# Dense-batch products with swapped matmul operands, a plane sum on the Vector engine and a PE transpose back, with the step schedule moved to match

A Trainium2 kernel in raw Bass, reviewed for correctness before it was run.

## The reference

~~~python
import numpy as np
import jax
import jax.numpy as jnp
def _softmax(x, axis=-1):
    return jax.nn.softmax(x, axis=axis)
def _gelu(x):
    return jax.nn.gelu(x, approximate=True)
def _silu(x):
    return jax.nn.silu(x)
def _sigmoid(x):
    return jax.nn.sigmoid(x)
def _layernorm(x, axis=-1, eps=1e-05):
    m = jnp.mean(x, axis=axis, keepdims=True)
    v = jnp.var(x, axis=axis, keepdims=True)
    return (x - m) / jnp.sqrt(v + eps)
def _scatter_add(tgt, idx, src, axis=0):
    return tgt.at[idx].add(src)
def _segment_sum(src, seg, n):
    return jax.ops.segment_sum(src, seg, n)
kernel_name = 'mk_gnn_preln_d1_gnn_r8_93fdd7'
def setup_inputs(seed: int=0):
    np.random.seed(seed)
    _w = jnp.asarray
    def _rec_inputs():
        import jax
        import jax.numpy as jnp
        _gk = jax.random.key(seed)
        x = -0.000202 + 1 * jax.random.normal(jax.random.fold_in(_gk, 1), (6250, 128), jnp.float32)
        _s = jax.random.randint(jax.random.fold_in(_gk, 2), (100000,), 0, 6250, jnp.int32)
        _d = jax.random.randint(jax.random.fold_in(_gk, 3), (100000,), 0, 6250, jnp.int32)
        _loop = jnp.arange(6250, dtype=jnp.int32)
        src = jnp.concatenate([_s, _d, _loop])
        dst = jnp.concatenate([_d, _s, _loop])
        _o = jnp.argsort(dst, stable=True)
        src = src[_o]
        dst = dst[_o]
        edge_type_3 = jax.random.randint(jax.random.fold_in(_gk, 12), (206250,), 0, 3, jnp.int32)
        node_type_3 = jax.random.randint(jax.random.fold_in(_gk, 13), (6250,), 0, 3, jnp.int32)
        return (x, src, dst, edge_type_3, node_type_3)
    x, src, dst, edge_type_3, node_type_3 = _rec_inputs()
    def _L0_gnn_setup():
        import jax, jax.numpy as jnp
        import numpy as np
        N_NODES = 6250
        N_EDGES = 100000
        D = 128
        T = 3
        NODE_IN = D + T * D
        key = jax.random.key(seed)
        ks = jax.random.split(key, 8)
        scale = 0.05
        return {'node_feature': jax.random.normal(ks[0], (N_NODES, D), jnp.float32), 'W_e': jax.random.normal(ks[1], (T, D, D), jnp.float32) * scale, 'b_e': jnp.zeros((T, D), jnp.float32), 'W_n': jax.random.normal(ks[2], (T, D, NODE_IN), jnp.float32) * scale, 'b_n': jnp.zeros((T, D), jnp.float32), 'edge_src': jax.random.randint(ks[3], (N_EDGES,), 0, N_NODES, jnp.int32), 'edge_dst': jax.random.randint(ks[4], (N_EDGES,), 0, N_NODES, jnp.int32), 'edge_type': jax.random.randint(ks[5], (N_EDGES,), 0, T, jnp.int32), 'node_type': jax.random.randint(ks[6], (N_NODES,), 0, T, jnp.int32)}
    _L0_gnn_all = _L0_gnn_setup()
    _L0_gnn_in = {k: v for k, v in _L0_gnn_all.items() if k in ('W_e', 'b_e', 'W_n', 'b_n')}
    del _L0_gnn_all
    return {'x': x, 'src': src, 'dst': dst, 'edge_type_3': edge_type_3, 'node_type_3': node_type_3, 'L0_gnn_W_e': _L0_gnn_in['W_e'], 'L0_gnn_b_e': _L0_gnn_in['b_e'], 'L0_gnn_W_n': _L0_gnn_in['W_n'], 'L0_gnn_b_n': _L0_gnn_in['b_n']}
def reference(x, src, dst, edge_type_3, node_type_3, L0_gnn_W_e, L0_gnn_b_e, L0_gnn_W_n, L0_gnn_b_n):
    import jax
    import jax.numpy as jnp
    def _L0_gnn_ref(node_feature, W_e, b_e, W_n, b_n, edge_src, edge_dst, edge_type, node_type):
        import jax, jax.numpy as jnp
        import numpy as np
        N_NODES = 6250
        N_EDGES = 100000
        D = 128
        T = 3
        NODE_IN = D + T * D
        N, Din = node_feature.shape
        n_types = W_e.shape[0]
        out_dim = W_e.shape[1]
        src = node_feature[edge_src]
        parts = [jax.nn.relu(node_feature)]
        for t in range(n_types):
            msg = jax.nn.relu(src @ W_e[t].T + b_e[t])
            msg = jnp.where((edge_type == t)[:, None], msg, jnp.zeros((), msg.dtype))
            parts.append(jax.ops.segment_sum(msg, edge_dst, num_segments=N))
        agg = jnp.concatenate(parts, axis=1)
        updated = jnp.zeros((N, out_dim), node_feature.dtype)
        for t in range(n_types):
            o = agg @ W_n[t].T + b_n[t]
            updated = jnp.where((node_type == t)[:, None], o, updated)
        return updated + node_feature
    h = jnp.maximum(_layernorm(x, axis=-1), 0.0)
    x = x + _L0_gnn_ref(h, L0_gnn_W_e, L0_gnn_b_e, L0_gnn_W_n, L0_gnn_b_n, src, dst, edge_type_3, node_type_3)
    return x
_drawn_inputs = setup_inputs
def setup_inputs(seed=0):
    import zlib
    import numpy as np
    out = dict(_drawn_inputs(seed))
    spreads = {'L0_gnn_b_e': (0.0, 0.1), 'L0_gnn_b_n': (0.0, 0.1)}
    factors = {}
    for name, (base, spread) in spreads.items():
        noise = np.random.default_rng([zlib.crc32(name.encode()), seed]).standard_normal(out[name].shape)
        drawn = base * np.exp(spread * noise) if base else spread * noise
        out[name] = jnp.asarray(drawn.astype(out[name].dtype))
    for name, factor in factors.items():
        out[name] = (out[name] * factor).astype(out[name].dtype)
    return out
~~~

## The kernel before

This version passed the check below.

Parts that the change does not touch are left out, as marked.

~~~python
import concourse.bass as bass
from concourse import mybir
from contextlib import ExitStack
F32 = mybir.dt.float32
I32 = mybir.dt.int32
BF16 = mybir.dt.bfloat16
F16 = mybir.dt.float16
ALU = mybir.AluOpType
ACT = mybir.ActivationFunctionType
AX_X = mybir.AxisListType.X
P = 128
T = 3
EPS = 1e-5
TPG = 4
GE = TPG * P
UN = 4
CHUNKS = (8, 24)
FAR = 1 << 20
PAD_TYPE = -8000000
BATCHES = 22
BG = 6
SLOTS = 6
OFF = (0, 3, 9, 11)
WID = (8, 8, 7, 9)
WS = 9
MID = 9
LEFT = 12
WG = 20
HB = 50
HH = HB // 2
HOTS = 3
MC = 7
SLOPE = 15.5
SLACK = 64
def build(nc, x, src, dst, etype, ntype, w_e, b_e, w_n, b_n, out):
    N, D = x.shape
    E = src.shape[0]
    NB = -(-N // P)
    NF = N // P
    NR = N - NF * P
    G = -(-E // GE)
    GF = E // GE
    ER = E - GF * GE
    GB = -(-G // P)
    TD = T * D
    ND = BATCHES * BG
    NS = G - ND
    GD = NS
    NQ = T * BATCHES
    NA = LEFT + NB * P + WG
    NP = D // P + T
    EW = GB * GE
    SB_ = -(-GD // P)
    DB = GD // P
    assert D == P and NR and ER and GF == G - 1 and GB == 4 and NB == MC * 7 and NB < HB
    assert 5 * EW <= T * NA and SLOTS >= GB and OFF[-1] + WS == WG and BG * WG <= 128 and T * HB * WS < 2048
    assert SLOPE * G * 1.0 <= N and DB >= 1
    table = nc.dram_tensor("message_table", [N, TD], F32, kind="Internal").ap()
    table_rows = table.rearrange("n (t d) -> (n t) d", t=T)
    D0, D1 = 1, NS - 4
    DENSE = [("build", k) for k in range(BG)]
    for q in range(1, NQ):
        for k in range(BG):
            DENSE += [("build", q * BG + k), ("prod", (q - 1) * MC + k)]
        DENSE.append(("prod", (q - 1) * MC + MC - 1))
    DENSE += [("prod", (NQ - 1) * MC + c) for c in range(MC)]
    def pieces(s):
        if s < D0 or s > D1:
            return []
        n, m = len(DENSE), D1 - D0 + 1
        return DENSE[n * (s - D0) // m:n * (s - D0 + 1) // m]
    PROD_STEP = {i: s for s in range(NS) for kind, i in pieces(s) if kind == "prod"}
    LAST = [PROD_STEP[q * MC + MC - 1] for q in range(NQ)]
    def done_in(g):
        if g < GD:
            return g
        return LAST[NQ - BATCHES + (g - GD) // BG] + 1
    READY = [max(done_in(g) for g in range(G) if SLOPE * g - SLACK <= (i + 1) * P - 1) for i in range(NB)]
    ORDER = sorted(range(NB), key=lambda i: (READY[i], i))
    FIN = []
    for i in ORDER:
        FIN.append(max(READY[i] + 1, FIN[-1] + 2 if FIN else 0))
    STEPS = FIN[-1] + 2
    ADD_S, ADD_D, THROUGH = [], [], []
    n = 0
    for s in range(STEPS):
        if s < NS:
            n += 1
            ADD_S.append(n)
        for q in range(NQ):
            if LAST[q] + 1 == s:
                n += BG
                ADD_D.append(n)
        THROUGH.append(n)
    def adds_of(s):
        return [q for q in range(NQ) if LAST[q] + 1 == s]
    def fin_at(s):
        return [j for j in range(NB) if FIN[j] == s]
    def split_step(m):
        t, c = divmod(m, MC)
        return c // 2 if t == 0 else PROD_STEP[(t * BATCHES - 1) * MC + c] + 1
    SPLIT = [split_step(m) for m in range(T * MC)]
    def splits_at(s):
        return [m for m in range(T * MC) if SPLIT[m] == s]
    with ExitStack() as ctx:
        def sb(name, shape, dt=F32):
            return ctx.enter_context(nc.sbuf_tensor(name, shape, dt))
        def sem(name):
            return ctx.enter_context(nc.semaphore(name))
        acc = sb("acc", [P, T, NA])
        nodes = acc[:, :, LEFT:LEFT + NB * P]
        flat = acc[:, :, :].rearrange("p t n -> p (t n)")
        mem = sb("mem", [P, NB * 3 * D // 2])
        planes = mem[:, :].bitcast(BF16).rearrange("p (h v d) -> p h v d", h=NB, v=3)
        rows = sb("rows", [P, SLOTS, TPG, D])
        def prep(a, k):
            return a[:, k * EW:(k + 1) * EW].rearrange("p (b j) -> p b j", b=GB)
        e_src, e_dst, e_typ = (prep(flat, k).bitcast(I32) for k in range(3))
        e_rel, e_ok = (prep(flat, k) for k in (3, 4))
        e_idx = rows[:, 0:GB, :, :].rearrange("p s u d -> p s (u d)")
        e_key = prep(mem, 0)
        e_jlo = mem[:, EW:2 * EW].rearrange("p (a b j) -> p a b j", a=2, b=2)
# ... lines 123 to 125 left out
        AB = HB * BG * WG
        JW = HB * sum(WID)
        JAT = [HB * sum(WID[:u]) for u in range(TPG)]
        arena = sb("arena", [P, AB + HOTS * JW // 2])
        counts = [arena[:, a * AB // 2:(a + 1) * AB // 2].bitcast(F16).rearrange("p (h c) -> p h c", h=HB)
                  for a in range(2)]
        jhot = arena[:, AB:AB + HOTS * JW // 2].bitcast(BF16).rearrange("p (a j) -> p a j", a=HOTS)
# ... lines 133 to 139 left out
        iota_l = sb("iota_l", [P, P], F16)
        ident = sb("ident", [P, P])
        lo = sb("lo", [P, GB])
        mid = sb("mid", [P, GB])
# ... lines 144 to 146 left out
        idx = sb("idx", [P, NS, TPG], I32)
        key = sb("key", [P, GD, TPG])
        jkey = sb("jkey", [P, ND, TPG])
        lkey = sb("lkey", [P, ND, TPG])
        col_s = sb("col_s", [1, -(-GD // 4) * 4], I32)
        col_d = sb("col_d", [1, BATCHES, 8], I32)
        flag = sb("flag", [1, 4], I32)
        we_raw = spare[:, 0:TD].rearrange("p (t i) -> p t i", t=T)
# ... lines 155 to 157 left out
        nt_raw = spare[:, 7 * TD:7 * TD + P].bitcast(I32)
        nt_f = spare[:, 7 * TD + P:7 * TD + 2 * P]
        iota_p = spare[:, 7 * TD + 2 * P:7 * TD + 3 * P]
        weT = sb("weT", [P, TD])
        wnT = sb("wnT", [P, NP, TD])
        be_3 = sb("be_3", [3, TD], BF16)
        bn_3 = sb("bn_3", [3, TD], BF16)
        ones = sb("ones", [3, P], BF16)
        pick = sb("pick", [3, 3])
        ntT = sb("ntT", [P, NB])
        mask = sb("mask", [P, T, NB])
        stats = sb("stats", [P, 4, 6])
        mv = sb("mv", [P, NB, 2])
        std = sb("std", [P, NB])
        rstd = sb("rstd", [P, NB])
        nbias = sb("nbias", [P, NB])
        eps = sb("eps", [P, 1])
        zero = sb("zero", [P, 1])
        work = sb("work", [P, 4 * TD + 8 * D])
        msg = work[:, 0:4 * TD].rearrange("p (s t) -> p s t", s=4)
        h = work[:, 4 * TD:4 * TD + 4 * D].rearrange("p (s d) -> p s d", s=4)
        hT = work[:, 4 * TD + 4 * D:4 * TD + 8 * D].rearrange("p (s d) -> p s d", s=4)
        st = [work[:, a * MC * D:(a + 1) * MC * D].rearrange("p (h d) -> p h d", h=MC) for a in range(2)]
        h_own = work[:, 4 * TD + 4 * D:4 * TD + 6 * D].rearrange("p (s d) -> p s d", s=2)
        hT_own = work[:, 4 * TD + 6 * D:4 * TD + 8 * D].rearrange("p (s d) -> p s d", s=2)
        xr = sb("xr", [P, 4, D])
        ps = [ctx.enter_context(nc.psum_tensor(f"ps{i}", [P, 512], F32)) for i in range(8)]
        psT = ps[0:2]
        psH = [ps[2], ps[3], ps[6], ps[7]]
        psE = ps[4:6]
        psC = ps[6]
        psS = ps[0:2]
        psB = ps[2:5]
        psQ = ps[5:7]
        psF = ps[7]
        edges_in = sem("edges_in")
        x_in = [sem(f"x_in{i}") for i in range(3)]
        we_in = sem("we_in")
        wn_in = sem("wn_in")
        bias_in = sem("bias_in")
        small_in = sem("small_in")
        zeroed = sem("zeroed")
        consts = sem("consts")
        ident_ok = sem("ident_ok")
        types_ok = sem("types_ok")
        bias_ok = sem("bias_ok")
        pads = sem("pads")
        xpad = sem("xpad")
        dv = sem("dv")
        w_t = sem("w_t")
        w_c = sem("w_c")
        stat = sem("stat")
        var_ok = sem("var_ok")
# ... lines 211 to 215 left out
        turn_t = sem("turn_t")
        turn_a = sem("turn_a")
        turn_d = sem("turn_d")
        ok_all = sem("ok_all")
        ctl_t = sem("ctl_t")
        ctl_ok = sem("ctl_ok")
        acc_zero = sem("acc_zero")
        h_ok = sem("h_ok")
        h_t = sem("h_t")
        hT_ok = sem("hT_ok")
        tab_mm = sem("tab_mm")
        tab_msg = [sem(f"tab_msg{i}") for i in range(UN)]
        tab_out = [sem(f"tab_out{i}") for i in range(UN)]
        landed = [sem(f"landed{i}") for i in range(SLOTS)]
        hot_ok = sem("hot_ok")
        grp_mm = sem("grp_mm")
        acc_add = sem("acc_add")
        m_in = [sem(f"m_in{i}") for i in range(2)]
        m_top = sem("m_top")
        m_rest = sem("m_rest")
        m_mid = sem("m_mid")
        m_low = sem("m_low")
        dhot_ok = sem("dhot_ok")
        d_build = sem("d_build")
        d_count = sem("d_count")
        d_prod = sem("d_prod")
        x_ld = [sem(f"x_ld{i}") for i in range(4)]
        o_st = [sem(f"o_st{i}") for i in range(4)]
        own_h = sem("own_h")
        own_add = sem("own_add")
        own_t = sem("own_t")
        own_st = sem("own_st")
        fin_mm = sem("fin_mm")
        fin_part = sem("fin_part")
        fin_ok = sem("fin_ok")
        fb_free = sem("fb_free")
        fb_in = sem("fb_in")
        fb_go = sem("fb_go")
        fb_land = sem("fb_land")
        fb_hot = sem("fb_hot")
        fb_mm = sem("fb_mm")
        fb_add = sem("fb_add")
        fb_iota = sem("fb_iota")
        fb_zero = sem("fb_zero")
        fb_x = sem("fb_x")
        fb_h = sem("fb_h")
        fb_xh = sem("fb_xh")
        fb_t = sem("fb_t")
        fb_hT = sem("fb_hT")
        fb_fin = sem("fb_fin")
        fb_part = sem("fb_part")
        fb_row = sem("fb_row")
        fb_out = sem("fb_out")
# ... lines 269 to 274 left out
        ROWS_OUT = [16 * len(range(s, NB, UN)) for s in range(UN)]
        SETS = "AAADDDADAD"
        EDGE_LOADS = 3 * (GB + 1) + 1
        CUTS = (0,) + CHUNKS + (NB,)
        def blk(i):
            return slice(i * D, (i + 1) * D)
        def act_has(i):
            return i % 2 == 0 or i < CHUNKS[1] - 3
        def set_sem(m):
            e = SETS[m]
            return turn_a if e == "A" else turn_d, SETS[:m + 1].count(e)
        def span_of(b, a, z):
            return max(a, b * P), min(z, (b + 1) * P)
        block = ctx.enter_context(nc.Block())
        @block.sync
# ... lines 290 to 350 left out
        def _(pool):
# ... lines 352 to 381 left out
            with pool.If(rest > 0):
                pool.wait_ge(d_prod, NQ * MC)
                pool.wait_ge(grp_mm, NS)
                pool.wait_ge(d_build, 2 * NQ * BG)
                pool.iota(fb_iw, [[1, TD]], base=1, channel_multiplier=0,
                          allow_small_or_imprecise_dtypes=True).then_inc(fb_iota, 1)
# ... lines 388 to 398 left out
        def _(pe):
            n = [0]
            def weight(a):
                if n[0] >= 2:
                    pe.wait_ge(w_c, n[0] - 1)
                pe.transpose(psT[n[0] % 2][:, 0:P], a, ident[:, :]).then_inc(w_t, 1)
                n[0] += 1
            pe.wait_ge(ident_ok, 1)
# ... lines 407 to 410 left out
            def tr(i):
                pe.wait_ge(h_ok, i + 1)
                pe.transpose(psT[i % 2][:, 0:P], h[:, i % UN, :], ident[:, :]).then_inc(h_t, 1)
            def mm(i):
                s = i % UN
# ... lines 416 to 420 left out
            def turn(m, cols):
                if m >= 2:
                    pe.wait_ge(*set_sem(m - 2))
                for u in range(TPG):
                    t = pe.transpose(psE[m % 2][:, u * P:(u + 1) * P], cols(u), ident[:, :])
                t.then_inc(turn_t, 1)
            def part(u):
                return slice(u * P, (u + 1) * P)
            pe.wait_ge(w_c, n[0])
            tr(0)
# ... lines 431 to 449 left out
            for b in range(GB):
                m = pe.matmul(psC[0:1, b * P:(b + 1) * P], lo[:, b:b + 1], ident[:, :], start=True, stop=True)
            m.then_inc(ctl_t, 1)
            pe.wait_ge(jkey_ok, 1)
# ... lines 454 to 456 left out
            pe.wait_ge(ok_all, 1)
            pe.matmul(psF[0:1, 0:P], all_ok[:, 0:1], ident[:, :], start=True, stop=True).then_inc(ctl_t, 1)
            def gathered(s):
                pe.wait_ge(landed[s % SLOTS], 16 * TPG * (s // SLOTS + 1))
                pe.wait_ge(hot_ok, s + 1)
                if s >= 2:
                    pe.wait_ge(acc_add, ADD_S[s - 2])
                to = psS[s % 2][:, 0:T * WG].rearrange("p (t w) -> p t w", t=T)
                for u in range(TPG):
                    m = pe.matmul(to[:, :, OFF[u]:OFF[u] + WS], rows[:, s % SLOTS, u, :],
                                  onehot[:, s % 4, u, :].rearrange("p (t w) -> p t w", t=T),
                                  start=(u == 0), stop=(u == TPG - 1), skip_group_check=True)
                m.then_inc(grp_mm, 1)
            def count(i):
                pe.wait_ge(dhot_ok, i + 1)
                for half in range(2):
                    m = 2 * i + half
                    if m >= 3:
                        pe.wait_ge(d_count, m - 2)
                    to = psB[m % 3][:, 0:HH * WG].rearrange("p (h w) -> p h w", w=WG)
                    for u in range(TPG):
                        a = JAT[u] + half * HH * WID[u]
                        t = pe.matmul(to[:, :, OFF[u]:OFF[u] + WID[u]], lhot[:, i % HOTS, u, 0:P],
                                      jhot[:, i % HOTS, a:a + HH * WID[u]],
                                      start=(u == 0), stop=(u == TPG - 1), skip_group_check=True)
                    t.then_inc(d_build, 1)
            def product(i):
                q, c = divmod(i, MC)
                if c == 0:
                    pe.wait_ge(d_count, 2 * BG * (q + 1))
                    if q >= 2:
                        pe.wait_ge(acc_add, ADD_D[q - 2])
                if q % BATCHES == 0:
                    pe.wait_ge(m_low, (q // BATCHES) * MC + c + 1)
                for e in range(MC):
                    for v in range(3):
                        m = pe.matmul(psQ[q % 2][:, 0:BG * WG], planes[:, c * MC + e, v, :],
                                      counts[q % 2][:, c * MC + e, :], start=(c + e + v == 0),
                                      stop=(c == MC - 1 and e == MC - 1 and v == 2))
                m.then_inc(d_prod, 1)
            def own_transpose(j):
                pe.wait_ge(own_h, j + 1)
                if j >= 1:
                    pe.wait_ge(fin_ok, j)
                pe.transpose(psF[:, TD:TD + P], h_own[:, j % 2, :], ident[:, :]).then_inc(own_t, 1)
            def finish(j):
                i = ORDER[j]
                pe.wait_ge(own_st, j + 1)
                pe.wait_ge(acc_add, THROUGH[READY[i]])
                pe.matmul(psF[:, 0:TD], ones[:, :], bn_3[:, :], start=True, stop=False)
                pe.matmul(psF[:, 0:TD], hT_own[:, j % 2, :], wnT[:, 0, :], start=False, stop=False)
                for t in range(T):
                    m = pe.matmul(psF[:, 0:TD], nodes[:, t, i * P:(i + 1) * P], wnT[:, 1 + t, :],
                                  start=False, stop=(t == T - 1))
                m.then_inc(fin_mm, 1)
            pe.wait_ge(w_c, n[0])
            pe.wait_ge(ctl_ok, 1)
            for s in range(STEPS):
                if s < NS:
                    gathered(s)
                for j in fin_at(s - 1):
                    finish(j)
                for j in fin_at(s):
                    own_transpose(j)
                for kind, i in pieces(s):
                    if kind == "build":
                        count(i)
                    else:
                        product(i)
            rest = pe.value_load(flag[0:1, 0:1], min_val=0, max_val=1)
            with pe.If(rest > 0):
                turns = pe.alloc_register("turns")
                pe.reg_mov(turns, 16 * TPG)
                with pe.Fori(0, G) as r:
                    pe.wait_ge(fb_land, pe.snap(turns, min_val=1))
                    pe.reg_add(turns, turns, 16 * TPG)
                    with pe.Fori(0, NB) as k:
                        pe.wait_ge(fb_hot, r * NB + (k + 1))
                        for u in range(TPG):
                            m = pe.matmul(psS[0][:, 0:TD], rows[:, 0, u, :], fb_one[:, u, :],
                                          start=(u == 0), stop=(u == TPG - 1))
                        m.then_inc(fb_mm, 1)
                with pe.Fori(0, NB) as i:
                    pe.wait_ge(fb_h, i + 1)
                    pe.transpose(psF[:, TD:TD + P], h_own[:, 0, :], ident[:, :]).then_inc(fb_t, 1)
                    pe.wait_ge(fb_hT, i + 1)
                    pe.matmul(psF[:, 0:TD], ones[:, :], bn_3[:, :], start=True, stop=False)
                    pe.matmul(psF[:, 0:TD], hT_own[:, 0, :], wnT[:, 0, :], start=False, stop=False)
                    for t in range(T):
                        m = pe.matmul(psF[:, 0:TD], fb_stage[:, t, :], wnT[:, 1 + t, :],
                                      start=False, stop=(t == T - 1))
                    m.then_inc(fb_fin, 1)
        @block.scalar
        def _(act):
# ... lines 551 to 586 left out
            for i in range(NB):
# ... lines 588 to 593 left out
                copy_t(i)
                if i >= 1 and act_has(i - 1):
                    relu(i - 1)
                if NB - 8 < i <= NB - 8 + SB_:
                    b = i - (NB - 8) - 1
                    a, z = span_of(b, 0, GD)
                    act.wait_ge(turn_t, b + 1)
                    act.copy(idx[:, a:z, :].rearrange("p g u -> p u g"),
# ... lines 602 to 607 left out
            for b in range(2):
                m = 2 * SB_ + 2 * b
                a, z = span_of(DB + b, GD, G)
                act.wait_ge(turn_t, m + 1)
                act.copy(jkey[:, a - GD:z - GD, :].rearrange("p g u -> p u g"),
                         psE[m % 2][:, :].rearrange("p (u g) -> p u g", u=TPG)[:, :, a - (DB + b) * P:z - (DB + b) * P]).then_inc(turn_a, 1)
            act.wait_ge(turn_t, len(SETS))
            act.wait_ge(ok_all, 1)
            act.copy(flat[:, 0:3 * EW], zero[:, 0:1].to_broadcast([P, 3 * EW])).then_inc(acc_zero, 1)
            def counted(i):
                q, k = divmod(i, BG)
                if k == 0 and q >= 2:
                    act.wait_ge(d_prod, (q - 1) * MC)
                for half in range(2):
                    m = 2 * i + half
                    act.wait_ge(d_build, m + 1)
                    act.copy(counts[q % 2][:, half * HH:(half + 1) * HH, k * WG:(k + 1) * WG],
                             psB[m % 3][:, 0:HH * WG].rearrange("p (h w) -> p h w", w=WG)).then_inc(d_count, 1)
            def split(m):
                t, c = divmod(m, MC)
                to = slice(c * MC, (c + 1) * MC)
                act.wait_ge(m_in[m % 2], 16 * sum(2 if a % MC == MC - 1 else 1 for a in range(m % 2, m + 1, 2)))
                if t >= 1:
                    act.wait_ge(d_prod, (t * BATCHES - 1) * MC + c + 1)
                act.copy(planes[:, to, 0, :], st[m % 2][:, :, :]).then_inc(m_top, 1)
                act.wait_ge(m_rest, m + 1)
                act.copy(planes[:, to, 1, :], st[m % 2][:, :, :]).then_inc(m_mid, 1)
            def own_norm(j):
                i = ORDER[j]
# ... lines 637 to 647 left out
            for s in range(STEPS):
                for j in fin_at(s):
                    own_copy(j)
                for kind, i in pieces(s):
                    if kind == "build":
                        counted(i)
                for m in splits_at(s):
# ... lines 655 to 658 left out
            with act.If(rest > 0):
                act.wait_ge(d_prod, NQ * MC)
                for a in range(4):
                    act.wait_ge(o_st[a], 16 * len(range(a, NB, 4)))
# ... lines 663 to 692 left out
        def _(dve):
# ... lines 694 to 706 left out
            dve.wait_ge(consts, 2)
            dve.tensor_scalar(ident[:, :], iota_p, iota_c[:, 0:1], None, ALU.is_equal).then_inc(ident_ok, 1)
            for k in range(3):
                link(dve.tensor_scalar(pick[:, k:k + 1], iota_c[0:3, 0:1], float(k), None, ALU.is_equal))
            def three_rows(b, to):
# ... lines 712 to 718 left out
                link(dve.scalar_tensor_tensor(out=to, in0=top[:, 1, :], scalar=pick[:, 1:2], in1=to,
                                              op0=ALU.mult, op1=ALU.add))
                return dve.scalar_tensor_tensor(out=to, in0=top[:, 2, :], scalar=pick[:, 2:3], in1=to,
                                                op0=ALU.mult, op1=ALU.add)
            dve.wait_ge(bias_in, 32)
            three_rows(0, be_3[:, :]).then_inc(bias_ok, 1)
            def sums(i):
                dve.bn_stats(stats[:, i % 4, :], xb[:, blk(i)]).then_inc(stat, 1)
            def moments(i):
                dve.wait_ge(stat, i + 1)
                return dve.bn_aggr(mv[:, i, :], stats[:, i % 4, :])
            def chunk_stats(a, b):
                sums(a)
# ... lines 732 to 762 left out
            def parts(a, u):
                return a[:, :, u * P:(u + 1) * P]
            sp_b = slice(0, SB_)
            de_b = slice(DB, GB)
            dve.wait_ge(edges_in, 16 * EDGE_LOADS)
            dve.wait_ge(consts, 8)
            link(dve.scalar_tensor_tensor(out=e_idx, in0=e_src, scalar=float(T), in1=e_typ, op0=ALU.mult, op1=ALU.add))
            dve.tensor_scalar(e_idx[:, GB - 1, :], e_idx[:, GB - 1, :], 0.0, None, ALU.max).then_inc(idx_ok, 1)
            relu(j)
            link(dve.tensor_reduce(mid[:, :], parts(e_dst, 2), AX_X, ALU.min))
            link(dve.tensor_reduce(lo[:, :], e_dst, AX_X, ALU.min))
            link(dve.scalar_tensor_tensor(out=lo[:, :], in0=mid[:, :], scalar=float(MID), in1=lo[:, :],
                                          op0=ALU.subtract, op1=ALU.min))
# ... lines 776 to 790 left out
            link(dve.scalar_tensor_tensor(out=e_key[:, sp_b, :], in0=e_typ[:, sp_b, :], scalar=float(WS),
                                          in1=e_rel[:, sp_b, :], op0=ALU.mult, op1=ALU.add))
            relu(j + 10)
            dve.scalar_tensor_tensor(out=e_key[:, sp_b, :], in0=e_key[:, sp_b, :], scalar=1.0, in1=e_ok[:, sp_b, :],
                                     op0=ALU.add, op1=ALU.mult).then_inc(key_ok, 1)
            j += 12
            while j < NB:
                relu(j)
                j += 2
            def take(to, b, m, a, z):
                dve.wait_ge(turn_t, m + 1)
                at = psE[m % 2][:, :].rearrange("p (u g) -> p u g", u=TPG)[:, :, a - b * P:z - b * P]
                return to.rearrange("p g u -> p u g"), at
            link(dve.tensor_scalar(e_hi, e_src[:, de_b, :], 7, None, ALU.arith_shift_right))
            dve.scalar_tensor_tensor(out=e_jlo[:, 1, :, :], in0=e_hi, scalar=-float(P), in1=e_src[:, de_b, :],
                                     op0=ALU.mult, op1=ALU.add)
            link(dve.scalar_tensor_tensor(out=e_th, in0=e_typ[:, de_b, :], scalar=float(HB), in1=e_hi,
                                          op0=ALU.mult, op1=ALU.add))
            for b in range(SB_):
                a, z = span_of(b, 0, GD)
                dve.tensor_copy(*take(key[:, a:z, :], b, SB_ + b, a, z)).then_inc(turn_d, 1)
            for u in range(TPG):
                m = dve.scalar_tensor_tensor(out=e_jlo[:, 0, :, u * P:(u + 1) * P], in0=parts(e_th, u),
                                             scalar=float(WID[u]), in1=parts(e_rel[:, de_b, :], u),
                                             op0=ALU.mult, op1=ALU.add)
            link(m)
            link(dve.scalar_tensor_tensor(out=e_jlo[:, 0, :, :], in0=e_jlo[:, 0, :, :], scalar=1.0,
                                          in1=e_ok[:, de_b, :], op0=ALU.add, op1=ALU.mult))
            dve.sem_inc(jkey_ok, 1)
            dve.wait_ge(small_in, 32)
            dve.tensor_copy(nt_f, nt_raw).then_inc(types_ok, 1)
            link(dve.scalar_tensor_tensor(out=e_ok, in0=e_typ, scalar=0.0, in1=e_ok, op0=ALU.is_lt, op1=ALU.max))
            dve.tensor_reduce(all_ok[:, :], e_ok.rearrange("p b j -> p (b j)"), AX_X, ALU.min).then_inc(ok_all, 1)
            dve.wait_ge(ctl_t, 1)
            dve.tensor_scalar(col_s[:, 0:GD], psC[0:1, 0:GD], float(LEFT), None, ALU.add)
            dve.tensor_scalar(col_d[:, :, 0:BG], psC[0:1, GD:G].rearrange("p (b k) -> p b k", k=BG), float(LEFT), None, ALU.add)
            for b in range(2):
                a, z = span_of(DB + b, GD, G)
                to, at = take(lkey[:, a - GD:z - GD, :], DB + b, 2 * SB_ + 2 * b + 1, a, z)
                dve.tensor_scalar(to, at, 1.0, None, ALU.add).then_inc(turn_d, 1)
            dve.wait_ge(ctl_t, 2)
            link(dve.tensor_reduce(rest_row[:, :], psF[0:1, 0:P], AX_X, ALU.min))
            dve.tensor_scalar(flag[:, 0:1], rest_row[:, :], -1.0, 1.0, ALU.mult, ALU.add).then_inc(ctl_ok, 1)
            dve.memset(flat[:, 3 * EW:5 * EW], 0.0).then_inc(acc_zero, 1)
            dve.wait_ge(w_c, T + T * NP + 1)
# ... lines 836 to 845 left out
            cols = [dve.alloc_register(f"col{k}") for k in range(4)]
            dense_cols = [dve.alloc_register(f"dense_col{k}") for k in range(8)]
            def at_col(reg):
                return bass.ds(dve.snap(reg, min_val=0, max_val=NA - WG), WG)
            def add_to(there, sums_, count):
                if count > 1:
                    dve.wait_ge(acc_add, count - 1)
                dve.tensor_tensor(there, sums_, there, ALU.add).then_inc(acc_add, 1)
            def add(s):
                if s % 4 == 0:
                    dve.load(cols, col_s[0:1, s:s + 4])
                dve.wait_ge(grp_mm, s + 1)
                add_to(acc[:, :, at_col(cols[s % 4])], psS[s % 2][:, 0:T * WG].rearrange("p (t w) -> p t w", t=T), ADD_S[s])
            def dense_hot(i):
                q, k = divmod(i, BG)
                t, b = divmod(q, BATCHES)
                g = b * BG + k
                if i >= HOTS:
                    dve.wait_ge(d_build, 2 * (i - HOTS + 1))
                for u in range(TPG):
                    w = WID[u]
                    dve.tensor_scalar(jhot[:, i % HOTS, JAT[u]:JAT[u] + HB * w], iota_j[w][:, :],
                                      float(t * HB * w), jkey[:, g, u:u + 1], ALU.add, ALU.is_equal)
                dve.tensor_tensor(lhot[:, i % HOTS, :, :], iota_l[:, :].unsqueeze(1).to_broadcast([P, TPG, P]),
                                  lkey[:, g, :].unsqueeze(2).to_broadcast([P, TPG, P]), ALU.is_equal).then_inc(dhot_ok, 1)
            def dense_add(q):
                t, b = divmod(q, BATCHES)
                dve.load(dense_cols, col_d[0:1, b, :])
                dve.wait_ge(d_prod, (q + 1) * MC)
                for k in range(BG):
                    add_to(acc[:, t, at_col(dense_cols[k])], psQ[q % 2][:, k * WG:(k + 1) * WG], ADD_D[q] - BG + k + 1)
            def plane_rests(m):
                tt, c = divmod(m, MC)
                to = slice(c * MC, (c + 1) * MC)
                dve.wait_ge(m_top, m + 1)
                dve.tensor_tensor(st[m % 2][:, :, :], st[m % 2][:, :, :], planes[:, to, 0, :], ALU.subtract).then_inc(m_rest, 1)
                dve.wait_ge(m_mid, m + 1)
                dve.tensor_tensor(planes[:, to, 2, :], st[m % 2][:, :, :], planes[:, to, 1, :], ALU.subtract).then_inc(m_low, 1)
            def own(j):
                dve.wait_ge(own_h, j + 1)
                dve.tensor_tensor(xr[:, j % 4, :], xr[:, j % 4, :], h_own[:, j % 2, :], ALU.add).then_inc(own_add, 1)
            def finish(j):
                i = ORDER[j]
                dve.wait_ge(own_add, j + 1)
                dve.wait_ge(fin_mm, j + 1)
                for t in range(T):
                    if t:
                        dve.wait_ge(fin_part, (T - 1) * j + t)
                    dve.scalar_tensor_tensor(out=xr[:, j % 4, :], in0=psF[:, t * D:(t + 1) * D], scalar=mask[:, t, i:i + 1],
                                             in1=xr[:, j % 4, :], op0=ALU.mult, op1=ALU.add).then_inc(
                                                 fin_part if t < T - 1 else fin_ok, 1)
            dve.wait_ge(tab_mm, NB)
            hot(0)
            dve.wait_ge(acc_zero, 3)
            for s in range(STEPS):
                if s + 1 < NS:
                    hot(s + 1)
                if s < NS:
                    add(s)
                for j in fin_at(s):
                    own(j)
                for j in fin_at(s - 1):
                    finish(j)
                for kind, i in pieces(s + 1):
                    if kind == "build":
                        dense_hot(i)
                for m in splits_at(s):
                    plane_rests(m)
                for q in adds_of(s):
                    dense_add(q)
            rest = dve.value_load(flag[0:1, 0:1], min_val=0, max_val=1)
            with dve.If(rest > 0):
                dve.wait_ge(fb_iota, 1)
                wide = [P, TPG, TD]
                dve.memset(flat[:, :], 0.0).then_inc(fb_zero, 1)
                dve.wait_ge(fb_zero, 1)
                def rest_group(r):
                    dve.scalar_tensor_tensor(out=fb_idx, in0=fb_raw[:, 0, :], scalar=float(T), in1=fb_raw[:, 1, :],
                                             op0=ALU.mult, op1=ALU.add)
                    dve.scalar_tensor_tensor(out=fb_key[0], in0=fb_raw[:, 2, :], scalar=float(T), in1=fb_raw[:, 1, :],
                                             op0=ALU.mult, op1=ALU.add)
                    dve.drain()
                    dve.tensor_scalar(fb_idx, fb_idx, 0, None, ALU.max)
                    dve.tensor_scalar(fb_key[0], fb_key[0], 1.0, None, ALU.add)
                    dve.drain()
                    dve.sem_inc(fb_go, 1)
                    with dve.Fori(0, NB) as k:
                        dve.tensor_tensor(fb_one, fb_iw.unsqueeze(1).to_broadcast(wide),
                                          fb_key[0].unsqueeze(2).to_broadcast(wide), ALU.is_equal).then_inc(fb_hot, 1)
                        dve.wait_ge(fb_hot, r * NB + (k + 1))
                        dve.tensor_scalar(fb_key[1], fb_key[0], float(TD), None, ALU.subtract)
                        dve.wait_ge(fb_mm, r * NB + (k + 1))
                        there = nodes[:, :, bass.ds(k * P, P)]
                        dve.tensor_tensor(there, psS[0][:, 0:TD].rearrange("p (n t) -> p t n", t=T), there,
                                          ALU.add).then_inc(fb_add, 1)
                        dve.wait_ge(fb_add, r * NB + (k + 1))
                        dve.tensor_copy(fb_key[0], fb_key[1])
# ... lines 943 to 954 left out
                with dve.Fori(0, NB) as i:
                    dve.wait_ge(fb_h, i + 1)
                    dve.tensor_tensor(xr[:, 0, :], xr[:, 0, :], h_own[:, 0, :], ALU.add).then_inc(fb_xh, 1)
                    dve.wait_ge(fb_xh, i + 1)
                    dve.wait_ge(fb_fin, i + 1)
                    for t in range(T):
                        if t:
                            dve.wait_ge(fb_part, i * (T - 1) + t)
                        dve.scalar_tensor_tensor(out=xr[:, 0, :], in0=psF[:, t * D:(t + 1) * D],
                                                 scalar=mask[:, t, bass.ds(i, 1)], in1=xr[:, 0, :],
                                                 op0=ALU.mult, op1=ALU.add).then_inc(fb_part if t < T - 1 else fb_row, 1)
_INS = ["x", "src", "dst", "edge_type_3", "node_type_3", "L0_gnn_W_e", "L0_gnn_b_e", "L0_gnn_W_n", "L0_gnn_b_n"]
def kernel(**inputs):
# ... lines 968 to 973 left out
    for name in _INS:
        a = _np.ascontiguousarray(inputs[name])
        arrays[f"in_{name}_dram"] = a
        args.append(nc.dram_tensor(f"in_{name}_dram", a.shape, _mybir.dt.from_np(a.dtype), kind="ExternalInput").ap())
    shape = _np.shape(inputs["x"])
    out = nc.dram_tensor("out_dram", shape, _mybir.dt.float32, kind="ExternalOutput").ap()
    build(nc, *args, out)
    r = _run(nc, [arrays], core_ids=[0])
    return r.results[0]["out_dram"]
~~~

## The change

The dense path multiplied three bf16 planes by a 120-column count matrix in three narrow matmuls per block. The new version makes the counts stationary and streams all three planes as one 384-column moving operand, so each block takes one matmul instead of three. The Vector engine then sums the three plane results into `slots`, and the PE transposes that sum into the free columns 384:504 of the same `psQ` bank. The existing windowed adds into `acc` read from there, and the add steps move from `LAST[q] + 1` to `LAST[q] + 3` to make room for the two new stages.

~~~diff
--- before.py
+++ after.py
@@ -73,9 +73,9 @@
     LAST = [PROD_STEP[q * MC + MC - 1] for q in range(NQ)]
     def done_in(g):
         if g < GD:
             return g
-        return LAST[NQ - BATCHES + (g - GD) // BG] + 1
+        return LAST[NQ - BATCHES + (g - GD) // BG] + 3
     READY = [max(done_in(g) for g in range(G) if SLOPE * g - SLACK <= (i + 1) * P - 1) for i in range(NB)]
     ORDER = sorted(range(NB), key=lambda i: (READY[i], i))
     FIN = []
     for i in ORDER:
@@ -87,14 +87,18 @@
         if s < NS:
             n += 1
             ADD_S.append(n)
         for q in range(NQ):
-            if LAST[q] + 1 == s:
+            if LAST[q] + 3 == s:
                 n += BG
                 ADD_D.append(n)
         THROUGH.append(n)
+    def sums_of(s):
+        return [q for q in range(NQ) if LAST[q] + 1 == s]
+    def turns_of(s):
+        return [q for q in range(NQ) if LAST[q] + 2 == s]
     def adds_of(s):
-        return [q for q in range(NQ) if LAST[q] + 1 == s]
+        return [q for q in range(NQ) if LAST[q] + 3 == s]
     def fin_at(s):
         return [j for j in range(NB) if FIN[j] == s]
     def split_step(m):
         t, c = divmod(m, MC)
@@ -180,8 +184,9 @@
         st = [work[:, a * MC * D:(a + 1) * MC * D].rearrange("p (h d) -> p h d", h=MC) for a in range(2)]
         h_own = work[:, 4 * TD + 4 * D:4 * TD + 6 * D].rearrange("p (s d) -> p s d", s=2)
         hT_own = work[:, 4 * TD + 6 * D:4 * TD + 8 * D].rearrange("p (s d) -> p s d", s=2)
         xr = sb("xr", [P, 4, D])
+        slots = sb("slots", [BG * WG, 2, D])
         ps = [ctx.enter_context(nc.psum_tensor(f"ps{i}", [P, 512], F32)) for i in range(8)]
         psT = ps[0:2]
         psH = [ps[2], ps[3], ps[6], ps[7]]
         psE = ps[4:6]
@@ -238,8 +243,10 @@
         dhot_ok = sem("dhot_ok")
         d_build = sem("d_build")
         d_count = sem("d_count")
         d_prod = sem("d_prod")
+        d_sum = sem("d_sum")
+        d_turn = sem("d_turn")
         x_ld = [sem(f"x_ld{i}") for i in range(4)]
         o_st = [sem(f"o_st{i}") for i in range(4)]
         own_h = sem("own_h")
         own_add = sem("own_add")
@@ -484,17 +491,22 @@
                 q, c = divmod(i, MC)
                 if c == 0:
                     pe.wait_ge(d_count, 2 * BG * (q + 1))
                     if q >= 2:
-                        pe.wait_ge(acc_add, ADD_D[q - 2])
+                        pe.wait_ge(d_sum, q - 1)
                 if q % BATCHES == 0:
                     pe.wait_ge(m_low, (q // BATCHES) * MC + c + 1)
                 for e in range(MC):
-                    for v in range(3):
-                        m = pe.matmul(psQ[q % 2][:, 0:BG * WG], planes[:, c * MC + e, v, :],
-                                      counts[q % 2][:, c * MC + e, :], start=(c + e + v == 0),
-                                      stop=(c == MC - 1 and e == MC - 1 and v == 2))
+                    m = pe.matmul(psQ[q % 2][0:BG * WG, 0:3 * D], counts[q % 2][:, c * MC + e, :],
+                                  planes[:, c * MC + e, :, :].rearrange("p v d -> p (v d)"), start=(c + e == 0),
+                                  stop=(c == MC - 1 and e == MC - 1))
                 m.then_inc(d_prod, 1)
+            def turn_slots(q):
+                pe.wait_ge(d_sum, q + 1)
+                if q >= 2:
+                    pe.wait_ge(acc_add, ADD_D[q - 2])
+                pe.transpose(psQ[q % 2][:, 3 * D:3 * D + BG * WG], slots[:, q % 2, :],
+                             ident[0:BG * WG, 0:BG * WG]).then_inc(d_turn, 1)
             def own_transpose(j):
                 pe.wait_ge(own_h, j + 1)
                 if j >= 1:
                     pe.wait_ge(fin_ok, j)
@@ -517,9 +529,16 @@
                 for j in fin_at(s - 1):
                     finish(j)
                 for j in fin_at(s):
                     own_transpose(j)
-                for kind, i in pieces(s):
+                for kind, i in pieces(s)[:1]:
+                    if kind == "build":
+                        count(i)
+                    else:
+                        product(i)
+                for q in turns_of(s):
+                    turn_slots(q)
+                for kind, i in pieces(s)[1:]:
                     if kind == "build":
                         count(i)
                     else:
                         product(i)
@@ -870,11 +889,18 @@
                                   lkey[:, g, :].unsqueeze(2).to_broadcast([P, TPG, P]), ALU.is_equal).then_inc(dhot_ok, 1)
             def dense_add(q):
                 t, b = divmod(q, BATCHES)
                 dve.load(dense_cols, col_d[0:1, b, :])
+                dve.wait_ge(d_turn, q + 1)
+                for k in range(BG):
+                    add_to(acc[:, t, at_col(dense_cols[k])], psQ[q % 2][:, 3 * D + k * WG:3 * D + (k + 1) * WG],
+                           ADD_D[q] - BG + k + 1)
+            def dense_sum(q):
                 dve.wait_ge(d_prod, (q + 1) * MC)
-                for k in range(BG):
-                    add_to(acc[:, t, at_col(dense_cols[k])], psQ[q % 2][:, k * WG:(k + 1) * WG], ADD_D[q] - BG + k + 1)
+                if q >= 2:
+                    dve.wait_ge(d_turn, q - 1)
+                dve.tensor_reduce(slots[:, q % 2, :], psQ[q % 2][0:BG * WG, 0:3 * D].rearrange("p (v d) -> p d v", v=3),
+                                  AX_X, ALU.add).then_inc(d_sum, 1)
             def plane_rests(m):
                 tt, c = divmod(m, MC)
                 to = slice(c * MC, (c + 1) * MC)
                 dve.wait_ge(m_top, m + 1)
@@ -910,8 +936,10 @@
                     if kind == "build":
                         dense_hot(i)
                 for m in splits_at(s):
                     plane_rests(m)
+                for q in sums_of(s):
+                    dense_sum(q)
                 for q in adds_of(s):
                     dense_add(q)
             rest = dve.value_load(flag[0:1, 0:1], min_val=0, max_val=1)
             with dve.If(rest > 0):
~~~

## The check

The check is the build for the chip, then a run in the instruction-level simulator with its race detector on. The run must end, and the outputs must be finite and agree with the reference within bounds. The ways it can end:

A. it passes
B. a data race: two accesses to the same memory (SBUF, PSUM or DRAM) that nothing orders, a PSUM bank conflict among them
C. a semaphore race: a wait that different increments can meet, or an increment or clear that is not ordered with a wait and can change what the wait sees
D. deadlock or hang: instructions wait on each other for ever, whether the build finds the cycle, the simulator stops, or the run times out
E. NaN or inf turns up in an output or on the way
F. wrong values: finite, but they differ from the reference by more than the check allows
G. a read of memory that was never written or still holds another tile's data, or an access out of bounds
H. the build refuses the kernel: no space, an operand or instruction that the hardware rules do not allow, or a check of the builder such as low-precision accumulation
I. the chip stops the program with an error

## The review, before the run

Sizes: N=6250 gives NB=49. E=206250 gives G=403, NS=271, NQ=66. DENSE has 858 pieces over 267 steps, about 3.21 per step.

**Shapes and maths, safe.** `counts[q % 2][:, c * MC + e, :]` is [128,120] and the planes view is [128,384], so the output is [120,384] fp32. Columns 384:504 take the transpose, and 504 ≤ 512. The operands already mixed F16 and BF16. `start=(c + e == 0)` opens one group per batch. The reduce over `p d v` sums the three planes in fp32.

**Space, probably safe.** `slots` adds 1 KiB per partition. The visible tensors come to roughly 199 KB against about 208 KiB (213 KB) usable. Some declarations are hidden.

**`slots`, safe.** The write in `dense_sum(q)` waits `d_turn` at q-1, so the transpose of q-2 has finished reading. The transpose waits `d_sum` at q+1.

**Counts, safe.** `ADD_D` and `adds_of` both use `LAST[q] + 3`, and a step's dense adds follow `add(s)` in both. The last batch ends at step 267 and adds at 270. READY reaches 270, so STEPS covers it. `d_sum` and `d_turn` have one producer each.

**Deadlock, safe.** PE step s waits only on Vector steps up to s-1: `d_sum` from `LAST+1` is needed at `LAST+2`. Vector step s waits on PE steps up to s.

**Transpose flags, safe.** `turn_slots(q)` runs at `LAST[q]+2`, after batch q's group was read. Batch q+2 first writes that bank at `LAST[q]+4` or +5, so no open group loses its bits.

**Bank `psQ[q % 2]`, the place that deserves the least trust.** The old product waited `acc_add, ADD_D[q - 2]` before reusing the bank. The new one waits only `pe.wait_ge(d_sum, q - 1)`. That covers the reduce's read of columns 0:384. It does not cover `dense_add(q-2)`, which two steps later still reads columns 384:504 of the same bank. The `ADD_D[q - 2]` wait now sits in `turn_slots(q)`, after the whole batch q product.

The schedule could still order the pair, so the steps need working out. Piece index i falls in step ceil(267(i+1)/858). The last product of q-2 has index 13q-8 and the first of q has 13q+7. That is 15 pieces, or 4.67 steps, so the gap is 4 or 5.

- Gap 5: `gathered(s)` waits `hot_ok` at s+1. `hot(s)` is issued at Vector step s-1, after `dense_add` at s-2. Ordered.
- Gap 4: for q=4, `LAST[2]`=15 (index 44), so `dense_add(2)` is in Vector step 18. The first product of batch 4 is index 59, in PE step 19.

In PE step 19, `gathered(19)` needs `hot_ok` 20, raised at the start of Vector step 18, and `acc_add` only through `ADD_S[17]`. No finish or own transpose falls there, since FIN is 13 and then 21. No `turn_slots` falls there either, because `LAST` is 15 and then 19.

The pieces are prod(3,6), build 30, prod(4,0), build 31. Build 30 needs `dhot_ok` 31, which Vector step 18 raises before reaching `dense_add(2)`. prod(4,0) then needs `d_count` 60 from ACT and `d_sum` 3 from Vector step 16.

None of these follows the six reads of `psQ[0][:, 384:504]`. While the Vector engine is still building hot matrix 31 and then adding, the PE may write `psQ[0][0:120, 0:384]`. About a third of the batches have this gap.

The columns are disjoint, so values might survive. The Trainium skill's page "PSUM — Partial Sum Buffer" says a PE write and a Vector read in the same bank and quadrant collide even at different columns. The kernel respects this elsewhere: `own_transpose` waits `fin_ok` although its columns differ from those `finish` reads. A detector that includes bank conflicts should report the pair. The repair is to wait `ADD_D[q - 2]` at c == 0 again.

A 11%, B 77%, C 1%, D 2%, E 1%, F 2%, G 2%, H 3%, I 1%

Forecast: B.

## The result

The version failed with a data race.

~~~text
PsumBankConflict: PSUM bank conflict (core 0): PE WRITE(ps5) and the earlier DVE READ(ps5) both use PSUM bank 5, partitions 0-31, and nothing orders them: the earlier instruction is DVE instruction #419 and engine PE is only synchronized with DVE instructions through #413. Two engines may not access one 2048-byte PSUM bank within the same 32-partition quadrant at the same time, reads included and whether or not their bytes overlap (here partitions 0-127 on DVE and 0-119 on PE): the bank is one single-ported RAM per partition and the hardware does not arbitrate. On trn2 the NEFF runs to completion and NRT reports TRAINIUM_NC_ERROR_TYPE_PSUM_COLLISION (NRT_EXEC_COMPLETED_WITH_ERR, code 1004), a colliding read can return corrupted data and a colliding Activation or DVE write is mostly dropped; measured for every pairing of a PE write, an Activation read or write and a DVE read or write in one block, clean across quadrants and across banks. Order the two with a semaphore wait, or put them on different banks. (neuron-cc's scheduler fences such pairs, in a pass concourse does not run; Tile serializes the accesses to each PSUM bank.)
Prior Instruction I-18169 : DVE TensorTensor out=[dt.float32@acc_set:R[DVE_tmp_18172][[18912, 128], [1, 20]]] in=[dt.float32@ps5_set+384:[[512, 128], [1, 20]], dt.float32@acc_set:R[DVE_tmp_18172][[18912, 128], [1, 20]]] op=AluOpType.add  update:S[acc_add]++1
Current Instruction I-5085 :  PE Matmult wait:S[d_sum]>=3 out=[dt.float32@ps5_set:[[512, 120], [1, 384]]] in=[dt.bfloat16@mem_set:[[18816, 128], [1, 384]], dt.float16@arena_set:[[16800, 128], [1, 120]]] start_tensor_calc=True stop_tensor_calc=False tile_size=(128, 128) tile_position=(0, 0) 
~~~

## The repair

A later version passed the same check. Against the failing version:

~~~diff
--- before.py
+++ after.py
@@ -486,30 +486,28 @@
                         t = pe.matmul(to[:, :, OFF[u]:OFF[u] + WID[u]], lhot[:, i % HOTS, u, 0:P],
                                       jhot[:, i % HOTS, a:a + HH * WID[u]],
                                       start=(u == 0), stop=(u == TPG - 1), skip_group_check=True)
                     t.then_inc(d_build, 1)
             def product(i):
                 q, c = divmod(i, MC)
                 if c == 0:
                     pe.wait_ge(d_count, 2 * BG * (q + 1))
                     if q >= 2:
-                        pe.wait_ge(d_sum, q - 1)
+                        pe.wait_ge(acc_add, ADD_D[q - 2])
                 if q % BATCHES == 0:
                     pe.wait_ge(m_low, (q // BATCHES) * MC + c + 1)
                 for e in range(MC):
                     m = pe.matmul(psQ[q % 2][0:BG * WG, 0:3 * D], counts[q % 2][:, c * MC + e, :],
                                   planes[:, c * MC + e, :, :].rearrange("p v d -> p (v d)"), start=(c + e == 0),
                                   stop=(c == MC - 1 and e == MC - 1))
                 m.then_inc(d_prod, 1)
             def turn_slots(q):
                 pe.wait_ge(d_sum, q + 1)
-                if q >= 2:
-                    pe.wait_ge(acc_add, ADD_D[q - 2])
                 pe.transpose(psQ[q % 2][:, 3 * D:3 * D + BG * WG], slots[:, q % 2, :],
                              ident[0:BG * WG, 0:BG * WG]).then_inc(d_turn, 1)
             def own_transpose(j):
                 pe.wait_ge(own_h, j + 1)
                 if j >= 1:
                     pe.wait_ge(fin_ok, j)
                 pe.transpose(psF[:, TD:TD + P], h_own[:, j % 2, :], ident[:, :]).then_inc(own_t, 1)
             def finish(j):
                 i = ORDER[j]
~~~

## Which parts matter

Each of these was run through the same check:

- only the part of the repair at lines 495 to 495 (from `pe.wait_ge(d_sum, q - 1)`) of the failing version: passed the check
- only the part of the repair at lines 505 to 506 (from `if q >= 2:`) of the failing version: failed with a data race, as before

## Why

The fault is the reuse guard of a `psQ` bank in `product`. The change replaced `pe.wait_ge(acc_add, ADD_D[q - 2])` with `pe.wait_ge(d_sum, q - 1)`. That wait covers the reduce in `dense_sum(q - 2)`, which reads columns 0:384. It does not cover `dense_add(q - 2)`, which reads columns 384:504 of the same bank two steps later. The `ADD_D[q - 2]` wait had moved into `turn_slots(q)`, which comes after all seven products of batch q in PE order.

The two instructions in the message can be counted out.

- The PE instruction carries `wait:S[d_sum]>=3`, so q - 1 = 3 and q = 4. `start_tensor_calc=True` makes it the matmul with `c + e == 0`, in `product(28)`. `psQ[0]` is `ps[5]`.
- The DVE instruction reads `ps5_set+384` for 20 columns, so it is the k = 0 add of an even batch. The adds of batch 0 are already ordered: `turn_slots(2)` waits for `ADD_D[0]` in PE step 17. That leaves `dense_add(2)`.

The schedule does not order them by itself. `LAST[2]` is 15, so `dense_sum(2)` falls in step 16, `turn_slots(2)` in step 17 and `dense_add(2)` in step 18.

PE step 19 holds prod(3,6), build 30, prod(4,0) and build 31. Before prod(4,0), the PE's latest knowledge of the Vector engine comes from build 30. That build waits for `dhot_ok` 31, raised by `dense_hot(30)` in Vector step 18.

After `dense_hot(30)`, the Vector engine runs `dense_hot(31)`, which is four `tensor_scalar` and one `tensor_tensor`. Then it runs the first add of `dense_add(2)`. Five instructions followed by the add fit the message's #413 and #419, if register loads and stand-alone semaphore waits are not numbered. The printed text does not confirm that numbering.

Batch 4 is the first to fail by this count. Batches 2 and 3 have a gap of five steps between `LAST[q - 2]` and their first product. There `gathered(s)` waits for a `hot_ok` that the Vector engine raises after the adds. Batch 4 has a gap of four.

The columns are disjoint, but the check works by bank and 32-partition quadrant, so it reports a conflict.

The line that repairs it is the one in `product`: `pe.wait_ge(acc_add, ADD_D[q - 2])` at c == 0. Alone, it passed. It is a cure: it holds the first write of batch q until the last of the six adds of batch q - 2 has finished. `add_to` makes each add wait for the one before it, so reaching that count means that every add up to and including those six has finished.

Nothing is lost by dropping the `d_sum` wait. `dense_add(q - 2)` waits for `d_turn` at q - 1, and that transpose waited for `d_sum` at q - 1.

Removing the two lines in `turn_slots` is cleanup. Alone, it failed with the same race. With the repaired `product`, that wait is redundant, because `turn_slots(q)` follows the first product of batch q on the same engine. The run of the first part, with the wait still in place, shows that it does no harm either.

## On a chip

It can do harm on a chip whenever the PE write and the Vector read overlap in time. The Trainium skill's page "PSUM — Partial Sum Buffer" reports that a TensorE write against a VectorE access in one bank and quadrant raises `PSUM_COLLISION` even at disjoint columns, and that colliding reads mostly return wrong data, which here would be added into `acc`. Whether the two overlap under real timing was not run.

## The review in hindsight

The review was right in letter and place. The deciding step was to ask which reads the new guard covers: "That covers the reduce's read of columns 0:384. It does not cover `dense_add(q-2)`".

It then did not stop at the missing wait but worked out whether the schedule orders the pair anyway. The gap of 4 or 5 steps separated the batches that are ordered through `hot_ok` from those that are not. It named batch 4, PE step 19 and `dense_add(2)`. The message fits: `S[d_sum]>=3` on the PE side and offset 384 in `ps5` on the DVE side.

It also named the last link that the PE has, build 30 through `dhot_ok` 31, which agrees with "only synchronized with DVE instructions through #413". The repair it proposed is the line that passed alone. No real flaw shows in the steps that led to the forecast.

## What to carry to other kernels

When a PSUM bank gains a second region with a later reader, check that the next write to that bank is ordered after every reader of the bank in the quadrants it writes, whichever region that reader uses, and not merely after the reader of the region being written. Disjoint columns do not help, because conflicts count by bank and 32-partition quadrant. When a wait moves from one instruction to a later one on the same engine, list every access between the two places that it used to protect. If a static step schedule seems to order the pair, work out the smallest gap over all trips and name the semaphore wait that orders the pair there: here batches 2 and 3 had a gap of five and the fault appeared at batch 4, with a gap of four.
